# A change to a kernel

A Trainium2 kernel in raw Bass. Each change is traced through the code before it is run; then its result is given, and at the end why.

## The inputs

From the reference program:

~~~python
kernel_name = 'mk_decoder_postln_d1_seqx_r8_ea30e3'
~~~

The reference program's inputs, by name, type and shape:

~~~text
x: float32 [2, 256, 256]
ctx_2048: float32 [2, 512, 256]
mask_BxS2_ik0: int32 [2, 512]
L0_attn_W_in: float32 [256, 768]
L0_attn_b_in: float32 [768]
L0_attn_W_out: float32 [256, 256]
L0_attn_b_out: float32 [256]
L0_attn_gamma: float32 [256]
L0_attn_beta: float32 [256]
L0_xattn_Wq: float32 [256, 256]
L0_xattn_bq: float32 [256]
L0_xattn_Wk: float32 [256, 256]
L0_xattn_bk: float32 [256]
L0_xattn_Wv: float32 [256, 256]
L0_xattn_bv: float32 [256]
L0_xattn_Wo: float32 [256, 256]
L0_xattn_bo: float32 [256]
L0_xattn_ln_gamma: float32 [256]
L0_xattn_ln_beta: float32 [256]
L0_xattn_residual_scale: float32 []
L0_ffn_gate_w: float32 [704, 256]
L0_ffn_up_w: float32 [704, 256]
L0_ffn_down_w: float32 [256, 704]
L0_ffn_gate_s: float32 [704]
L0_ffn_up_s: float32 [704]
L0_ffn_down_s: float32 [256]
~~~

## The kernel

This version passes the check below. Parts that the changes do not touch are left out, as marked.

~~~python
from contextlib import ExitStack
import numpy as np
import concourse.bass as bass
from concourse import mybir
ALU = mybir.AluOpType
ACT = mybir.ActivationFunctionType
F32 = mybir.dt.float32
BF16 = mybir.dt.bfloat16
I32 = mybir.dt.int32
P = 128
B = 2
S = 256
T = 512
D = 256
ROT = D // 2
DC = D // P
TT = S // P
KT = T // P
NH = 16
HD = D // NH
HG = 4
NG = NH // HG
FC = 6
EPS = 1e-5
SCORE_SCALE = 1.0 / np.sqrt(HD)
# ... lines 26 to 29 left out
Q_PARTS = (0, 1, 2, 0, 1, 2, 0, 1)
K_PARTS = (0, 0, 0, 1, 1, 1, 2, 2)
C_GAMMA, C_BETA, C_BIN, C_BQ, C_BK, C_GS, C_US, C_RS = 0, 2, 4, 6, 8, 10, 16, 22
# ... lines 33 to 38 stand in the diff
        self.before = {}
        count = [0] * 8
        last = {}
        for name, banks in jobs:
            count[banks[0]] += 1
            self.at[name] = (banks, count[banks[0]])
            self.before[name] = []
            for k in banks:
                if k in last and last[k] not in self.before[name]:
                    self.before[name].append(last[k])
                last[k] = name
# ... lines 50 to 61 stand in the diff
        jobs += [(("scores", b, s), [2 * (s % 2), 2 * (s % 2) + 1]) for s in range(2)]
        for s in range(steps):
            if s + 2 < steps:
# ... lines 65 to 88 left out
    return Plan(jobs), [name for name, _ in jobs]
PLAN, ORDER = plan()
def decoder_layer(nc, x, ctx_t, mask_cols, cols, rows, rope_cos, rope_sin, w_in, w_out,
                  wq_t, wk_t, wv_t, wo_t, gate_t, up_t, down_t, out):
    with ExitStack() as stack:
        def sb(name, shape, dt=F32):
            return stack.enter_context(nc.sbuf_tensor(name, shape, dt))
        def sem(name):
            return stack.enter_context(nc.semaphore(name))
        def per_batch(name):
            return [sem(f"{name}{b}") for b in range(B)]
        w_in_sb = sb("w_in_sb", [P, DC, 3 * D])
        w_out_sb = sb("w_out_sb", [P, DC, D])
        wq_sb = sb("wq_sb", [P, DC, D])
        wk_sb = sb("wk_sb", [P, DC, D])
        wv_sb = sb("wv_sb", [P, DC, D])
        wo_sb = sb("wo_sb", [P, DC, D])
        gate_sb = sb("gate_sb", [P, DC, FC * P])
        up_sb = sb("up_sb", [P, DC, FC * P])
        down_sb = sb("down_sb", [P, FC, D])
        col = sb("col", [P, NCOL])
        row = sb("row", [P, NROW])
        cos = sb("cos", [P, TT, ROT])
        sin = sb("sin", [P, TT, ROT])
        mask_sb = sb("mask_sb", [P, B * KT], I32)
        mask_bias = sb("mask_bias", [P, B * KT])
        ident = sb("ident", [P, P])
        power = sb("power", [P, 4])
        res2 = sb("res2", [P, 2])
        x_sb = sb("x_sb", [P, B * TT, D])
        x2b = sb("x2b", [P, B * TT, D])
# ... lines 120 to 124 left out
        z = sb("z", [P, B * TT, D])
        z_t = sb("z_t", [P, DC, B * S])
        kv = sb("kv", [P, TT, 2, D])
        turned = sb("turned", [P, TT, 2, ROT])
        crossed = sb("crossed", [P, TT, 2, ROT])
        kv_prod = sb("kv_prod", [P, B, TT, D])
        squares = sb("squares", [P, TT, 2, D], BF16)
        norm_sq = sb("norm_sq", [P, B, TT, 2])
        norm_inv = sb("norm_inv", [P, B, TT, 2])
        pair_inv = sb("pair_inv", [P, B, TT])
        gate_a = sb("gate_a", [P, B, DC])
        aq_t = sb("aq_t", [P, DC, B * S])
        x1 = sb("x1", [P, B * TT, D])
# ... lines 138 to 151 stand in the diff
        total_inv = sb("total_inv", [P, TT, HG])
        ctx_out_t = sb("ctx_out_t", [P, DC, S])
        ctx_out = crossed[:].rearrange("p t a r -> p t (a r)")
# ... lines 155 to 168 stand in the diff
        const_ready = sem("const_ready")
        ident_ready = sem("ident_ready")
        mask_ready = sem("mask_ready")
# ... lines 172 to 176 left out
        pool_step = sem("pool_step")
        z_ready = per_batch("z_ready")
        crossed_ready = per_batch("crossed_ready")
# ... lines 180 to 188 stand in the diff
        clipped = sem("clipped")
        weights_used = sem("weights_used")
        final_ready = sem("final_ready")
        stored = sem("stored")
        def filled(*job):
            banks, n = PLAN.at[job]
            return bank_filled[banks[0]], n
        def taken(*job):
            banks, n = PLAN.at[job]
            return bank_taken[banks[0]], n
        def bank(*job):
            return PLAN.at[job][0][0]
        def full(*job):
            return bank_filled[bank(*job)], 1
        def take(*job):
            return bank_taken[bank(*job)], 1
        STEPS = NG * KT
        def used(n):
            if n % KT == KT - 1:
                return filled("pv", *divmod(n // KT, NG))
# ... lines 209 to 213 left out
        def _(sp):
            def by_chunk(a):
                return a.rearrange("(c p) n -> p c n", p=P)
            def batch(b, n):
# ... lines 218 to 264 stand in the diff
            sp.wait_ge(stored, 16 * B * TT)
        @block.gpsimd
        def _(pool):
            steps = [0]
            def link(ins):
                steps[0] += 1
                ins.then_inc(pool_step, 1)
                pool.wait_ge(pool_step, steps[0])
            nc.gpsimd.memset(power[:], -0.5).then_inc(const_ready, 1)
            link(nc.gpsimd.memset(ident[:], 0.0))
            nc.gpsimd.affine_select(out=ident[:], in_=ident[:], compare_op=ALU.not_equal, fill=1.0, base=0,
# ... lines 276 to 279 left out
                uses[0] += 1
                pool.wait_ge(var_ready, uses[0])
                nc.gpsimd.tensor_tensor(rstd[:, b, :], var_eps[:, b, :], power[:, 0:TT], ALU.pow).then_inc(rstd_ready, 1)
# ... lines 283 to 299 stand in the diff
                pool.wait_ge(*taken("kv", b, 1))
                if b > 0:
                    pool.wait_ge(prod_ready[b - 1], 2)
                for odd in range(2):
                    for t in range(TT):
                        last = nc.gpsimd.tensor_tensor(
                            crossed[:, t, :, odd::2], kv[:, t, :, 1 - odd:ROT:2],
                            sin[:, t, odd::2].unsqueeze(1).to_broadcast([P, 2, ROT // 2]), ALU.mult)
                last.then_inc(crossed_ready[b], 1)
            def norms(b):
                pool.wait_ge(norms_ready[b], 2 * TT)
                link(nc.gpsimd.tensor_tensor(norm_inv[:, b], norm_sq[:, b], power[:, 0:4].rearrange("p (a c) -> p a c", a=2), ALU.pow))
                nc.gpsimd.tensor_tensor(pair_inv[:, b], norm_inv[:, b, :, 0], norm_inv[:, b, :, 1], ALU.mult).then_inc(pair_ready[b], 1)
            cross_terms(0)
            norms(0)
# ... lines 315 to 323 stand in the diff
                pool.wait_ge(x1_ready[b], 2)
# ... lines 325 to 332 stand in the diff
                pool.wait_ge(var_ready, uses[0])
                link(nc.gpsimd.tensor_tensor(rstd[:, b, :], var_eps[:, b, :], power[:, 0:TT], ALU.pow))
                nc.gpsimd.tensor_tensor(rstd_rs[:, b, :], rstd[:, b, :],
                                        res2[:, 0:1].to_broadcast([P, TT]), ALU.mult).then_inc(rstd_ready, 1)
# ... lines 337 to 343 left out
                pool.wait_ge(var_ready, uses[0])
                nc.gpsimd.tensor_tensor(rstd[:, 1, t:t + 1], var_eps[:, 1, t:t + 1], power[:, 0:1], ALU.pow).then_inc(rstd_ready, 1)
        @block.scalar
# ... lines 347 to 362 stand in the diff
                    last = nc.scalar.activation(z_t[:, c, S * b:S * (b + 1)], ps[:, bank("zt", b), S * c:S * (c + 1)],
# ... lines 364 to 403 stand in the diff
                    kt = s % KT
                    e = exp_of(b, s)
                    act.wait_ge(*filled("scores", b, s))
                    if e > NE:
                        act.wait_ge(*used(e - NE - 1))
                    k0 = bank("scores", b, s)
                    nc.scalar.activation(weights[:, (e - 1) % NE], ps[:, k0:k0 + 2, :].rearrange("p a (h s) -> p (a h) s", h=2),
                                         ACT.Exp, scale=SCORE_SCALE,
                                         bias=mask_bias[:, b * KT + kt:b * KT + kt + 1]).then_inc(*take("scores", b, s))
# ... lines 413 to 418 stand in the diff
                pair[0] += 1
                if pair[0] > 2:
                    before = pair[0] - 3
                    act.wait_ge(*taken("up", before // (FC // 2), before % (FC // 2)))
                for i in range(2):
                    last = nc.scalar.activation(silu[:, (pair[0] - 1) % 2, i, :], ps[:, bank("gate", b, m), S * i:S * (i + 1)], ACT.Silu,
                                         scale=col[:, C_GS + 2 * m + i:C_GS + 2 * m + i + 1])
                last.then_inc(*take("gate", b, m))
# ... lines 427 to 432 left out
        def _(dve):
            steps = [0]
            def link(ins):
                steps[0] += 1
                ins.then_inc(dve_step, 1)
                dve.wait_ge(dve_step, steps[0])
            roots, root_of = [0], [0] * B
            def row_of(start, width=D):
                return row[:, start:start + width].unsqueeze(1).to_broadcast([P, TT, width])
            def moments(b, src, scale=None, eps=EPS, tiles=range(TT)):
# ... lines 443 to 445 left out
                link(last)
                for t in tiles:
                    last = nc.vector.bn_aggr(mean_var[:, b, t, :], stats[:, b, t, :])
                link(last)
                a, z_ = tiles[0], tiles[-1] + 1
                nc.vector.tensor_scalar(var_eps[:, b, a:z_], mean_var[:, b, a:z_, 1], 1.0 if scale is None else scale,
                                        eps, ALU.mult, ALU.add).then_inc(var_ready, 1)
                roots[0] += 1
                root_of[b] = roots[0]
            def normalise(b, src, dst, ready, factor=rstd, tiles=range(TT)):
                dve.wait_ge(rstd_ready, root_of[b])
                for t in tiles:
                    nc.vector.tensor_scalar(dst(t), src(t), mean_var[:, b, t, 0:1], factor[:, b, t:t + 1],
                                            ALU.subtract, ALU.mult).then_inc(ready, 1)
            for b in range(B):
                dve.wait_ge(loaded[f"x{b}"], 16)
                moments(b, lambda t: x_sb[:, TT * b + t, :])
                normalise(b, lambda t: x_sb[:, TT * b + t, :], lambda t: z[:, TT * b + t, :], z_ready[b])
            dve.wait_ge(loaded["mask"], 16)
            nc.vector.tensor_scalar(mask_bias[:], mask_sb[:], 0.5, MASKED, ALU.is_le, ALU.mult).then_inc(mask_ready, 1)
            dve.wait_ge(loaded["col"], 16)
            nc.vector.tensor_scalar(res2[:, 0:1], col[:, C_RS:C_RS + 1], 0.0, 0.3, ALU.max, ALU.min).then_inc(res_ready, 1)
            dve.wait_ge(res_ready, 1)
            nc.vector.tensor_tensor(res2[:, 1:2], res2[:, 0:1], res2[:, 0:1], ALU.mult).then_inc(res_ready, 1)
            dve.wait_ge(loaded["row"], 16)
            for t in range(B * TT):
# ... lines 472 to 490 stand in the diff
                nc.vector.tensor_tensor(kv_prod[:, b, :, 0:ROT], turned[:, :, 0, :], turned[:, :, 1, :], ALU.mult).then_inc(prod_ready[b], 1)
            def gate_queries(b):
                dve.wait_ge(*filled("a", b))
                nc.vector.tensor_scalar(gate_a[:, b, :], ps[:, bank("a", b), 0:DC], 0.5, 0.5,
                                        ALU.mult, ALU.add).then_inc(*take("a", b))
                dve.wait_ge(*taken("a", b))
                dve.wait_ge(*filled("aq", b))
                for c in range(DC):
                    last = nc.vector.tensor_scalar(aq_t[:, c, S * b:S * (b + 1)], ps[:, bank("aq", b), S * c:S * (c + 1)],
                                            col[:, C_BIN + c:C_BIN + c + 1], gate_a[:, b, c:c + 1],
                                            ALU.add, ALU.mult)
                last.then_inc(*take("aq", b))
            def v_bias(b, n):
                dve.wait_ge(*filled("v", b, n))
                dve.wait_ge(v_ones, b + 1)
                for i in range(2):
                    kt = b * KT + 2 * n + i
                    last = nc.vector.tensor_tensor(v_sb[:, kt, :, 0:HD],
                                            ps[:, bank("v", b, n), D * i:D * (i + 1)].rearrange("p (h d) -> p h d", d=HD),
                                            row[:, R_BV:R_BV + D].rearrange("p (h d) -> p h d", d=HD), ALU.add)
                last.then_inc(*take("v", b, n))
            def stream1_sum(b):
                h1 = x2b[:, TT * b:TT * (b + 1)]
                dve.wait_ge(*filled("y", b))
                nc.vector.tensor_tensor(h1, ps[:, bank("y", b), :].rearrange("p (t d) -> p t d", t=TT), h1,
                                        ALU.add).then_inc(*take("y", b))
                dve.wait_ge(*taken("y", b))
# ... lines 518 to 559 stand in the diff
                dve.wait_ge(*filled("pv", b, g))
                if n >= 2:
                    dve.wait_ge(*filled("pvt", *divmod(n - 2, NG)))
                nc.vector.tensor_copy(pv_sb[:, n % 2, :], ps[:, bank("pv", b, g), 0:S]).then_inc(*take("pv", b, g))
            def normalise_ctx(b, g):
                dve.wait_ge(*filled("pvt", b, g))
                t_view = ps[:, bank("pvt", b, g), 0:TT * P].rearrange("p (t h r) -> p t h r", t=TT, r=32)
                link(nc.vector.reciprocal(total_inv[:], t_view[:, :, :, HD]))
                for t in range(TT):
                    last = nc.vector.tensor_tensor(
                        ctx_out[:, t, g * HG * HD:(g + 1) * HG * HD].rearrange("p (h d) -> p h d", d=HD),
                        t_view[:, t, :, 0:HD], total_inv[:, t].unsqueeze(2).to_broadcast([P, HG, HD]), ALU.mult)
                last.then_inc(*take("pvt", b, g))
            def take_ctx(b, c):
                dve.wait_ge(*filled("ctxt", b, c))
                if b > 0:
                    dve.wait_ge(*filled("delta", b - 1))
                nc.vector.tensor_copy(ctx_out_t[:, c, :], ps[:, bank("ctxt", b, c), 0:S]).then_inc(*take("ctxt", b, c))
            def stream2_norm(b):
                dve.wait_ge(*filled("delta", b))
                nc.vector.tensor_tensor(delta, ps[:, bank("delta", b), :].rearrange("p (t d) -> p t d", t=TT),
                                        row_of(R_BO), ALU.add).then_inc(*take("delta", b))
                dve.wait_ge(*taken("delta", b))
                moments(b, lambda t: delta[:, t, :], scale=res2[:, 1:2])
            def stream2_sum(b):
                dve.wait_ge(rstd_ready, root_of[b])
                for t in range(TT):
                    last = nc.vector.tensor_scalar(delta[:, t, :], delta[:, t, :], mean_var[:, b, t, 0:1], rstd_rs[:, b, t:t + 1],
                                                   ALU.subtract, ALU.mult)
                link(last)
                link(nc.vector.tensor_tensor(delta, delta, row_of(R_LG), ALU.mult))
                dve.wait_ge(x1b_ready[b], 1)
                link(nc.vector.tensor_tensor(delta, delta, x1b[:, TT * b:TT * (b + 1)], ALU.add))
# ... lines 593 to 596 left out
            for b in range(B):
                for s in range(STEPS):
                    e = exp_of(b, s)
# ... lines 600 to 607 stand in the diff
                            take_pv(b, g)
                        elif b > 0:
# ... lines 610 to 627 left out
            def gated(b, m):
                dve.wait_ge(*filled("up", b, m))
                pair[0] += 1
                dve.wait_ge(*taken("gate", b, m))
                if b > 0:
                    dve.wait_ge(*filled("down", b - 1, TT - 1))
                for i in range(2):
                    last = nc.vector.scalar_tensor_tensor(out=hidden[:, 2 * m + i, :], in0=ps[:, bank("up", b, m), S * i:S * (i + 1)],
                                                   scalar=col[:, C_US + 2 * m + i:C_US + 2 * m + i + 1],
                                                   in1=silu[:, (pair[0] - 1) % 2, i, :], op0=ALU.mult,
                                                   op1=ALU.mult)
                last.then_inc(*take("up", b, m))
            def output(b, tiles):
                tiles = list(tiles)
                dve.wait_ge(*((x2_ready[B - 1], TT) if b == 0 else (final_ready, TT * b)))
                for t in tiles:
                    dve.wait_ge(*filled("down", b, t))
                    nc.vector.tensor_tensor(delta[:, t, :], ps[:, bank("down", b, t), 0:D], row[:, R_DS:R_DS + D],
                                            ALU.mult).then_inc(*take("down", b, t))
                dve.wait_ge(*taken("down", b, tiles[-1]))
# ... lines 648 to 665 left out
        def _(pe):
            done = []
            def begin(*job):
                assert ORDER[len(done)] == job, (ORDER[len(done)], job)
                done.append(job)
                for earlier in PLAN.before[job]:
                    pe.wait_ge(*taken(*earlier))
            def transposes(job, src, ready, need):
                begin(*job)
                pe.wait_ge(ready, need)
                for c in range(DC):
                    for t in range(TT):
                        last = nc.tensor.transpose(ps[:, bank(*job), S * c + P * t:S * c + P * (t + 1)],
                                                   src[:, TT * job[1] + t, P * c:P * (c + 1)], ident[:])
                last.then_inc(*full(*job))
            def k_proj(b, c):
# ... lines 682 to 685 left out
                last.then_inc(*full("k", b, c))
            def kv_proj(b, t):
                begin("kv", b, t)
                n = TT * b + t
                for i in range(DC):
                    last = nc.tensor.matmul(ps[:, bank("kv", b, t), :], z_t[:, i, P * n:P * (n + 1)],
                                            w_in_sb[:, i, D:3 * D], start=(i == 0), stop=(i == DC - 1))
                last.then_inc(*full("kv", b, t))
            def feature_proj(job, w, src):
                b = job[1]
                begin(*job)
                for c in range(DC):
                    for i in range(DC):
                        last = nc.tensor.matmul(ps[:, bank(*job), S * c:S * (c + 1)], w[:, i, P * c:P * (c + 1)],
                                                src[:, i, S * b:S * (b + 1)], start=(i == 0), stop=(i == DC - 1))
                last.then_inc(*full(*job))
            def token_proj(job, w, src, offset):
                begin(*job)
                for t in range(TT):
                    for i in range(DC):
                        last = nc.tensor.matmul(ps[:, bank(*job), D * t:D * (t + 1)],
                                                src[:, i, offset + P * t:offset + P * (t + 1)], w[:, i, :],
                                                start=(i == 0), stop=(i == DC - 1))
                last.then_inc(*full(*job))
            def similarity(b):
                begin("a", b)
                pe.wait_ge(prod_ready[b], 2)
                pe.wait_ge(pair_ready[b], 1)
                for c in range(DC):
                    for t in range(TT):
                        last = nc.tensor.matmul(ps[:, bank("a", b), c:c + 1], kv_prod[:, b, t, P * c:P * (c + 1)],
                                                pair_inv[:, b, t:t + 1], start=(t == 0), stop=(t == TT - 1))
                last.then_inc(*full("a", b))
            def y_proj(b):
                pe.wait_ge(*taken("aq", b))
                token_proj(("y", b), w_out_sb, aq_t, S * b)
            def q_proj(b):
# ... lines 723 to 758 stand in the diff
            def scores(b, s):
                g, kt = divmod(s, KT)
                begin("scores", b, s)
                k0 = bank("scores", b, s)
# ... lines 763 to 770 stand in the diff
                e = exp_of(b, s)
                if kt == 0:
                    begin("pv", b, g)
                pe.wait_ge(clipped, e)
                for j in range(HG):
                    last = nc.tensor.matmul(ps[32 * j:32 * (j + 1), bank("pv", b, g), 0:S],
                                            v_sb[:, b * KT + kt, g * HG + j, :], weights[:, (e - 1) % NE, j, :],
                                            start=(kt == 0), stop=(kt == KT - 1))
                last.then_inc(*(full("pv", b, g) if kt == KT - 1 else (weights_used, 1)))
            def transpose_pv(b, g):
                n = b * NG + g
                begin("pvt", b, g)
                pe.wait_ge(*taken("pv", b, g))
                for t in range(TT):
                    last = nc.tensor.transpose(ps[:, bank("pvt", b, g), P * t:P * (t + 1)],
                                               pv_sb[:, n % 2, P * t:P * (t + 1)], ident[:])
                last.then_inc(*full("pvt", b, g))
            def transpose_ctx(b, c):
                begin("ctxt", b, c)
                pe.wait_ge(*taken("pvt", b, 2 * c))
                pe.wait_ge(*taken("pvt", b, 2 * c + 1))
                for t in range(TT):
                    last = nc.tensor.transpose(ps[:, bank("ctxt", b, c), P * t:P * (t + 1)],
                                               ctx_out[:, t, P * c:P * (c + 1)], ident[:])
                last.then_inc(*full("ctxt", b, c))
            def out_proj(b):
                pe.wait_ge(*taken("ctxt", b, 0))
                pe.wait_ge(*taken("ctxt", b, 1))
# ... lines 799 to 805 stand in the diff
                scores(b, 0)
                scores(b, 1)
# ... lines 808 to 825 left out
            def inner(kind, w, b, m):
                begin(kind, b, m)
                for i in range(2):
                    f = 2 * m + i
                    for c in range(DC):
                        last = nc.tensor.matmul(ps[:, bank(kind, b, m), S * i:S * (i + 1)], w[:, c, P * f:P * (f + 1)],
                                                x2_t[:, c, S * b:S * (b + 1)], start=(c == 0), stop=(c == DC - 1))
                last.then_inc(*full(kind, b, m))
            def down(b, t):
                begin("down", b, t)
                for f in range(FC):
                    pe.wait_ge(*taken("up", b, f // 2))
                    last = nc.tensor.matmul(ps[:, bank("down", b, t), 0:D], hidden[:, f, P * t:P * (t + 1)],
                                            down_sb[:, f, :], start=(f == 0), stop=(f == FC - 1))
                last.then_inc(*full("down", b, t))
            pe.wait_ge(loaded["gate"], 16)
            pe.wait_ge(loaded["up"], 16)
            pe.wait_ge(*taken("x2t", 0))
# ... lines 844 to 851 left out
            pe.wait_ge(loaded["down"], 16)
# ... lines 853 to 855 left out
            pe.wait_ge(*taken("x2t", 1))
# ... lines 857 to 910 left out
~~~

## The check

Each version is built for the chip and then run in the instruction-level simulator with its race detector on. The run must end, and the outputs must be finite and agree with the reference within bounds. A version can fail by a data race, a semaphore race, a deadlock, NaN or inf, wrong values, a read of memory that it has not written, or a refusal by the build. The simulator fills memory that was never written with NaN and refuses most reads of bytes that still belong to an earlier tile.

## Change 1, to the kernel above

~~~diff
--- before.py
+++ after.py
@@ -33,6 +33,9 @@
 NCOL = 23
 R_BKV, R_BOUT, R_BV, R_BO, R_LG, R_LB, R_DS = 0, 512, 768, 1024, 1280, 1536, 1792
 NROW = 2048
+WARM_UP = 40
+def head_slot(h):
+    return h % (NH // DC) * DC + h // (NH // DC)
 class Plan:
     def __init__(self, jobs):
         self.at = {}
@@ -50,12 +53,10 @@
 def plan():
     jobs = [
         (("zt", 0), [0]), (("kv", 0, 0), [1]), (("kv", 0, 1), [2]), (("zt", 1), [3]), (("aq", 0), [4]),
-        (("kv", 1, 0), [5]), (("kv", 1, 1), [6]), (("aq", 1), [7]),
-        (("k", 0, 0), [0]), (("a", 0), [3]), (("k", 0, 1), [1]), (("y", 0), [2]),
-        (("a", 1), [3]), (("v", 0, 0), [5]), (("y", 1), [6]),
-        (("x1t", 0), [0]), (("v", 0, 1), [1]), (("q", 0), [2]),
-        (("x1t", 1), [3]), (("k", 1, 0), [4]), (("q", 1), [5]), (("k", 1, 1), [7]),
-        (("v", 1, 0), [6]), (("v", 1, 1), [4]),
+        (("kv", 1, 0), [5]), (("kv", 1, 1), [6]), (("a", 0), [0]), (("aq", 1), [7]), (("y", 0), [1]),
+        (("k", 0, 0), [2]), (("a", 1), [3]), (("k", 0, 1), [0]), (("x1t", 0), [5]), (("y", 1), [6]),
+        (("q", 0), [4]), (("v", 0, 0), [7]), (("v", 0, 1), [1]), (("x1t", 1), [3]), (("q", 1), [5]),
+        (("k", 1, 0), [2]), (("k", 1, 1), [0]), (("v", 1, 0), [6]), (("v", 1, 1), [7]),
     ]
     for b in range(B):
         steps = NG * KT
@@ -138,14 +139,12 @@
         x1b = sb("x1b", [P, B * TT, D])
         x1_t = sb("x1_t", [P, DC, B * S])
         ctx_sb = sb("ctx_sb", [P, DC, B * T])
-        k_f = sb("k_f", [P, DC, T])
         k_rest = sb("k_rest", [P, DC, T])
         k_part = [sb(f"k_part{i}", [P, DC, T], BF16) for i in range(3)]
-        q_f = sb("q_f", [P, DC, S])
         q_rest = sb("q_rest", [P, DC, S])
         q_part = [sb(f"q_part{i}", [P, DC, S], BF16) for i in range(3)]
-        k_stack = sb("k_stack", [P, NH, B * T], BF16)
-        q_stack = sb("q_stack", [P, NH, B * S], BF16)
+        k_stack = sb("k_stack", [P, B, NH, T], BF16)
+        q_stack = sb("q_stack", [P, B, NH, S], BF16)
         v_sb = sb("v_sb", [P, B * KT, NH, 32])
         weights = sb("weights", [P, NE, HG, S])
         pv_sb = sb("pv_sb", [P, 2, S])
@@ -155,14 +154,14 @@
         delta = turned[:].rearrange("p t a r -> p t (a r)")
         x2 = x2b[:]
         x2_t = z_t[:]
-        silu = k_f[:].rearrange("p c (a s) -> p c a s", a=2)
+        silu = k_rest[:].rearrange("p c (a s) -> p c a s", a=2)
         hidden = ctx_sb[:].rearrange("p c (f s) -> p (c f) s", s=S)[:, 0:FC]
         final = z[:]
         ps = stack.enter_context(nc.psum_tensor("ps", [P, 8, 512], F32))
         q_scratch = nc.dram_tensor("q_scratch", (B, 3, HD, NH, S), BF16, kind="Internal").ap()
         k_scratch = nc.dram_tensor("k_scratch", (B, 3, HD, NH, T), BF16, kind="Internal").ap()
         loaded = {n: sem(f"loaded_{n}") for n in
-                  ("x0", "x1", "col", "row", "late_row", "cos", "sin", "mask", "ctx0", "ctx1", "wk", "wv", "w_in", "w_out",
+                  ("x0", "x1", "col", "row", "late_row", "cos", "sin", "mask", "ctx0", "ctx1", "wk", "wv", "w_kv", "w_q", "w_out",
                    "wq", "wo", "gate", "up", "down")}
         bank_filled = [sem(f"bank_filled{k}") for k in range(8)]
         bank_taken = [sem(f"bank_taken{k}") for k in range(8)]
@@ -180,9 +179,10 @@
         prod_ready = per_batch("prod_ready")
         norms_ready, pair_ready = per_batch("norms_ready"), per_batch("pair_ready")
         x1_ready, x1b_ready, x2_ready = per_batch("x1_ready"), per_batch("x1b_ready"), per_batch("x2_ready")
-        kpart_ready, krest_ready = per_batch("kpart_ready"), per_batch("krest_ready")
+        k1_ready, krest_ready = per_batch("k1_ready"), per_batch("krest_ready")
         k2_ready, k3_ready = per_batch("k2_ready"), per_batch("k3_ready")
-        qpart_ready = per_batch("qpart_ready")
+        q1_ready, qrest_ready = per_batch("q1_ready"), per_batch("qrest_ready")
+        q2_ready, q3_ready = per_batch("q2_ready"), per_batch("q3_ready")
         k_stored = [[sem(f"k_stored{b}{i}") for i in range(3)] for b in range(B)]
         q_stored = [[sem(f"q_stored{b}{i}") for i in range(3)] for b in range(B)]
         k_stacked, q_stacked = per_batch("k_stacked"), per_batch("q_stacked")
@@ -218,47 +218,59 @@
                 return slice(n * b, n * (b + 1))
             x_v = x.rearrange("(t p) d -> p t d", p=P)
             sp.dma_start(x_sb[:, batch(0, TT)], x_v[:, batch(0, TT)]).then_inc(loaded["x0"], 16)
-            sp.dma_start(w_in_sb[:], by_chunk(w_in)).then_inc(loaded["w_in"], 16)
+            sp.dma_start(w_in_sb[:, :, D:], by_chunk(w_in)[:, :, D:]).then_inc(loaded["w_kv"], 16)
             sp.dma_start(x_sb[:, batch(1, TT)], x_v[:, batch(1, TT)]).then_inc(loaded["x1"], 16)
             sp.dma_start(row[:, 0:R_BV], rows[:, 0:R_BV].to_broadcast([P, R_BV])).then_inc(loaded["row"], 16)
             sp.dma_start(cos[:], rope_cos.rearrange("(t p) d -> p t d", p=P)).then_inc(loaded["cos"], 16)
             sp.dma_start(sin[:], rope_sin.rearrange("(t p) d -> p t d", p=P)).then_inc(loaded["sin"], 16)
+            sp.dma_start(w_in_sb[:, :, 0:D], by_chunk(w_in)[:, :, 0:D]).then_inc(loaded["w_q"], 16)
+            sp.dma_start(w_out_sb[:], by_chunk(w_out)).then_inc(loaded["w_out"], 16)
             sp.dma_start(wk_sb[:], by_chunk(wk_t)).then_inc(loaded["wk"], 16)
             sp.dma_start(ctx_sb[:, :, batch(0, T)], by_chunk(ctx_t)[:, :, batch(0, T)]).then_inc(loaded["ctx0"], 16)
-            sp.dma_start(w_out_sb[:], by_chunk(w_out)).then_inc(loaded["w_out"], 16)
+            sp.dma_start(wq_sb[:], by_chunk(wq_t)).then_inc(loaded["wq"], 16)
             sp.dma_start(wv_sb[:], by_chunk(wv_t)).then_inc(loaded["wv"], 16)
             sp.dma_start(row[:, R_BV:], rows[:, R_BV:].to_broadcast([P, NROW - R_BV])).then_inc(loaded["late_row"], 16)
-            sp.dma_start(wq_sb[:], by_chunk(wq_t)).then_inc(loaded["wq"], 16)
             sp.dma_start(ctx_sb[:, :, batch(1, T)], by_chunk(ctx_t)[:, :, batch(1, T)]).then_inc(loaded["ctx1"], 16)
             sp.dma_start(wo_sb[:], by_chunk(wo_t)).then_inc(loaded["wo"], 16)
             sp.dma_start(gate_sb[:], by_chunk(gate_t)).then_inc(loaded["gate"], 16)
             sp.dma_start(up_sb[:], by_chunk(up_t)).then_inc(loaded["up"], 16)
             sp.dma_start(down_sb[:], by_chunk(down_t)).then_inc(loaded["down"], 16)
-            def store_part(scratch, part, i, stored_, b):
-                for c in range(DC):
-                    sp.dma_start(scratch[b, i, :, NH // DC * c:NH // DC * (c + 1)].rearrange("d h t -> h d t"),
-                                 part[i][:, c]).then_inc(stored_[b][i], 16)
-            def move_k(b):
-                for i, ready in enumerate([(kpart_ready[b], 2), (k2_ready[b], 1), (k3_ready[b], 1)]):
-                    sp.wait_ge(*ready)
-                    store_part(k_scratch, k_part, i, k_stored, b)
-                for n, i in enumerate(K_PARTS):
-                    sp.wait_ge(k_stored[b][i], 16 * DC)
-                    sp.dma_start(k_stack[HD * n:HD * (n + 1), :, batch(b, T)], k_scratch[b, i]).then_inc(k_stacked[b], 16)
-            def move_q(b):
+            def store_part(scratch, part, i, b, stored_):
+                sp.dma_start(scratch[b, i].rearrange("d (h c) t -> h d (c t)", c=DC),
+                             part[i][:].rearrange("p c t -> p (c t)")).then_inc(stored_[b][i], 16)
+            def store_k(b, i):
+                sp.wait_ge(*[(k1_ready[b], DC), (k2_ready[b], 1), (k3_ready[b], 1)][i])
+                store_part(k_scratch, k_part, i, b, k_stored)
+            def store_q(b, i):
+                sp.wait_ge([q1_ready, q2_ready, q3_ready][i][b], 1)
+                store_part(q_scratch, q_part, i, b, q_stored)
+            def stack_k(b, i):
+                n, blocks = K_PARTS.index(i), K_PARTS.count(i)
+                sp.wait_ge(k_stored[b][i], 16)
+                sp.dma_start(k_stack[HD * n:HD * (n + blocks), b].rearrange("p h t -> p (h t)"),
+                             k_scratch[b, i].rearrange("d h t -> d (h t)").unsqueeze(0).to_broadcast(
+                                 [blocks, HD, NH * T])).then_inc(k_stacked[b], 16)
+            def stack_q(b):
                 for i in range(3):
-                    sp.wait_ge(qpart_ready[b], i + 1)
-                    store_part(q_scratch, q_part, i, q_stored, b)
-                for i in range(3):
-                    sp.wait_ge(q_stored[b][i], 16 * DC)
+                    sp.wait_ge(q_stored[b][i], 16)
                 for n in range(0, len(Q_PARTS), 3):
                     parts = Q_PARTS[n:n + 3]
-                    sp.dma_start(q_stack[HD * n:HD * (n + len(parts)), :, batch(b, S)],
-                                 q_scratch[b, 0:len(parts)].rearrange("i d h t -> (i d) h t")).then_inc(q_stacked[b], 16)
-            move_k(0)
-            move_q(0)
-            move_q(1)
-            move_k(1)
+                    sp.dma_start(q_stack[HD * n:HD * (n + len(parts)), b].rearrange("p h t -> p (h t)"),
+                                 q_scratch[b, 0:len(parts)].rearrange("i d h t -> (i d) (h t)")).then_inc(q_stacked[b], 16)
+            for b in range(B):
+                for i in range(3):
+                    (store_k if b == 0 else store_q)(b, i)
+                if b == 0:
+                    stack_k(b, 0)
+                for i in range(3):
+                    (store_q if b == 0 else store_k)(b, i)
+                if b == 0:
+                    stack_k(b, 1)
+                    stack_k(b, 2)
+                stack_q(b)
+                if b > 0:
+                    for i in range(3):
+                        stack_k(b, i)
             for n in range(B * TT):
                 sp.wait_ge(final_ready, n + 1)
                 sp.dma_start(out[n * P:(n + 1) * P, :], final[:, n, :]).then_inc(stored, 16)
@@ -283,17 +295,6 @@
             inverse_root(0)
             inverse_root(1)
             nc.gpsimd.memset(v_sb[:, 0:KT], 1.0).then_inc(v_ones, 1)
-            def k_remainder(b, n):
-                if n == 0:
-                    pool.wait_ge(kpart_ready[b], 2)
-                    pool.wait_ge(*taken("k", b, 0))
-                    pool.wait_ge(*taken("k", b, 1))
-                    nc.gpsimd.tensor_tensor(k_rest[:], k_f[:], k_part[0][:], ALU.subtract).then_inc(krest_ready[b], 1)
-                else:
-                    pool.wait_ge(k2_ready[b], 1)
-                    if b > 0:
-                        pool.wait_ge(k_stored[b - 1][2], 16 * DC)
-                    nc.gpsimd.tensor_tensor(k_part[2][:], k_rest[:], k_part[1][:], ALU.subtract).then_inc(k3_ready[b], 1)
             def cross_terms(b):
                 pool.wait_ge(loaded["sin"], 16)
                 pool.wait_ge(*taken("kv", b, 0))
@@ -315,9 +316,7 @@
             cross_terms(1)
             norms(1)
             nc.gpsimd.memset(v_sb[:, KT:2 * KT], 1.0).then_inc(v_ones, 1)
-            k_remainder(0, 0)
             inverse_root(0)
-            k_remainder(0, 1)
             inverse_root(1)
             pool.wait_ge(loaded["late_row"], 16)
             for b in range(B):
@@ -325,8 +324,6 @@
                 nc.gpsimd.tensor_tensor(x1b[:, TT * b:TT * (b + 1)], x1[:, TT * b:TT * (b + 1)],
                                         row[:, R_LB:R_LB + D].unsqueeze(1).to_broadcast([P, TT, D]),
                                         ALU.add).then_inc(x1b_ready[b], 1)
-            k_remainder(1, 0)
-            k_remainder(1, 1)
             pool.wait_ge(res_ready, 2)
             def after_cross(b):
                 uses[0] += 1
@@ -347,16 +344,31 @@
         def _(act):
             act.dma_start(col[:], cols).then_inc(loaded["col"], 16)
             act.dma_start(mask_sb[:], mask_cols).then_inc(loaded["mask"], 16)
-            def k_bias(b, c):
+            def k_first(b, c):
                 act.wait_ge(*filled("k", b, c))
                 if b > 0:
-                    act.wait_ge(krest_ready[b - 1], 1)
-                nc.scalar.activation(k_f[:, c, :], ps[:, bank("k", b, c), :], ACT.Identity,
-                                     bias=col[:, C_BK + c:C_BK + c + 1]).then_inc(*take("k", b, c))
-                act.wait_ge(*taken("k", b, c))
-                if b > 0:
-                    act.wait_ge(k_stored[b - 1][0], 16 * DC)
-                nc.scalar.activation(k_part[0][:, c, :], k_f[:, c, :], ACT.Copy).then_inc(kpart_ready[b], 1)
+                    act.wait_ge(k_stored[b - 1][0], 16)
+                nc.scalar.activation(k_part[0][:, c, :], ps[:, bank("k", b, c), :], ACT.Identity,
+                                     bias=col[:, C_BK + c:C_BK + c + 1]).then_inc(k1_ready[b], 1)
+            def k_second(b):
+                act.wait_ge(*taken("k", b, 0))
+                act.wait_ge(*taken("k", b, 1))
+                if b > 0:
+                    act.wait_ge(k_stored[b - 1][1], 16)
+                nc.scalar.activation(k_part[1][:], k_rest[:], ACT.Copy).then_inc(k2_ready[b], 1)
+            def q_first(b):
+                act.wait_ge(*filled("q", b))
+                if b > 0:
+                    act.wait_ge(q_stored[b - 1][0], 16)
+                for c in range(DC):
+                    last = nc.scalar.activation(q_part[0][:, c, :], ps[:, bank("q", b), S * c:S * (c + 1)], ACT.Identity,
+                                                bias=col[:, C_BQ + c:C_BQ + c + 1])
+                last.then_inc(q1_ready[b], 1)
+            def q_second(b):
+                act.wait_ge(*taken("q", b))
+                if b > 0:
+                    act.wait_ge(q_stored[b - 1][1], 16)
+                nc.scalar.activation(q_part[1][:], q_rest[:], ACT.Copy).then_inc(q2_ready[b], 1)
             def z_scale(b):
                 act.wait_ge(*filled("zt", b))
                 for c in range(DC):
@@ -364,40 +376,37 @@
                                                 ACT.Identity, scale=col[:, C_GAMMA + c:C_GAMMA + c + 1],
                                                 bias=col[:, C_BETA + c:C_BETA + c + 1])
                 last.then_inc(*take("zt", b))
-            def square_norms(b):
-                if b > 0:
+            def square_norms(b, t):
+                if b > 0 and t == 0:
                     act.wait_ge(norms_ready[b - 1], 2 * TT)
-                for t in range(TT):
-                    act.wait_ge(*taken("kv", b, t))
-                    for n in range(2):
-                        nc.scalar.activation(squares[:, t, n, :], kv[:, t, n, :], ACT.Square,
-                                             accum_out=norm_sq[:, b, t, n:n + 1]).then_inc(norms_ready[b], 1)
+                act.wait_ge(*taken("kv", b, t))
+                for n in range(2):
+                    nc.scalar.activation(squares[:, t, n, :], kv[:, t, n, :], ACT.Square,
+                                         accum_out=norm_sq[:, b, t, n:n + 1]).then_inc(norms_ready[b], 1)
             def copy_t(job, b, dst):
                 act.wait_ge(*filled(job, b))
                 nc.scalar.activation(dst[:, :, S * b:S * (b + 1)],
                                      ps[:, bank(job, b), :].rearrange("p (c s) -> p c s", c=DC), ACT.Copy).then_inc(*take(job, b))
-            def q_bias(b):
-                act.wait_ge(*filled("q", b))
-                if b > 0:
-                    act.wait_ge(qpart_ready[b - 1], 3)
-                for c in range(DC):
-                    last = nc.scalar.activation(q_f[:, c, :], ps[:, bank("q", b), S * c:S * (c + 1)], ACT.Identity,
-                                         bias=col[:, C_BQ + c:C_BQ + c + 1])
-                last.then_inc(*take("q", b))
             nc.scalar.preload_act_table(ACT.Exp)
             act.wait_ge(loaded["col"], 16)
             z_scale(0)
+            square_norms(0, 0)
             z_scale(1)
-            square_norms(0)
-            square_norms(1)
-            k_bias(0, 0)
-            k_bias(0, 1)
+            square_norms(0, 1)
+            square_norms(1, 0)
+            square_norms(1, 1)
+            k_first(0, 0)
+            k_first(0, 1)
             copy_t("x1t", 0, x1_t)
-            q_bias(0)
+            k_second(0)
+            q_first(0)
+            q_second(0)
             copy_t("x1t", 1, x1_t)
-            k_bias(1, 0)
-            q_bias(1)
-            k_bias(1, 1)
+            q_first(1)
+            q_second(1)
+            k_first(1, 0)
+            k_first(1, 1)
+            k_second(1)
             act.wait_ge(mask_ready, 1)
             for b in range(B):
                 for s in range(STEPS):
@@ -413,6 +422,7 @@
                     if b == 1 and s == 15:
                         copy_t("x2t", 0, x2_t)
             nc.scalar.preload_act_table(ACT.Silu)
+            act.wait_ge(k3_ready[1], 1)
             pair = [0]
             def silus(b, m):
                 act.wait_ge(*filled("gate", b, m))
@@ -472,19 +482,20 @@
                 last = nc.vector.scalar_tensor_tensor(out=x2b[:, t], in0=x_sb[:, t], scalar=2.0,
                                                       in1=row[:, R_BOUT:R_BOUT + D], op0=ALU.mult, op1=ALU.add)
             link(last)
-            def first_attention(b):
-                for t in range(TT):
-                    dve.wait_ge(*filled("kv", b, t))
-                    if b > 0 and t == 0:
-                        dve.wait_ge(norms_ready[b - 1], 2 * TT)
-                    nc.vector.tensor_tensor(kv[:, t].rearrange("p a d -> p (a d)"), ps[:, bank("kv", b, t), :],
-                                            row[:, R_BKV:R_BKV + 2 * D], ALU.add).then_inc(*take("kv", b, t))
+            def kv_bias(b, t):
+                dve.wait_ge(*filled("kv", b, t))
+                if b > 0 and t == 0:
+                    dve.wait_ge(norms_ready[b - 1], 2 * TT)
+                nc.vector.tensor_tensor(kv[:, t].rearrange("p a d -> p (a d)"), ps[:, bank("kv", b, t), :],
+                                        row[:, R_BKV:R_BKV + 2 * D], ALU.add).then_inc(*take("kv", b, t))
+            def cosine_terms(b):
                 dve.wait_ge(*taken("kv", b, 0))
                 dve.wait_ge(*taken("kv", b, 1))
                 for t in range(TT):
                     nc.vector.tensor_tensor(turned[:, t], kv[:, t, :, 0:ROT],
                                             cos[:, t].unsqueeze(1).to_broadcast([P, 2, ROT]), ALU.mult)
                 nc.vector.tensor_tensor(kv_prod[:, b, :, ROT:], kv[:, :, 0, ROT:], kv[:, :, 1, ROT:], ALU.mult).then_inc(prod_ready[b], 1)
+            def products(b):
                 dve.wait_ge(prod_ready[b], 1)
                 dve.wait_ge(crossed_ready[b], 1)
                 link(nc.vector.tensor_tensor(turned[:], turned[:], crossed[:], ALU.add))
@@ -518,42 +529,61 @@
                 moments(b, lambda t: x2b[:, TT * b + t, :])
             def stream1_norm(b):
                 normalise(b, lambda t: x2b[:, TT * b + t, :], lambda t: x1[:, TT * b + t, :], x1_ready[b])
-            def k_second(b):
-                dve.wait_ge(krest_ready[b], 1)
-                if b > 0:
-                    dve.wait_ge(k_stored[b - 1][1], 16 * DC)
+            def k_remainder(b, c):
+                dve.wait_ge(k1_ready[b], c + 1)
+                if b > 0:
                     dve.wait_ge(k3_ready[b - 1], 1)
-                nc.vector.tensor_copy(k_part[1][:], k_rest[:]).then_inc(k2_ready[b], 1)
-            def split_q(b):
-                dve.wait_ge(*taken("q", b))
-                if b > 0:
-                    dve.wait_ge(q_stored[b - 1][0], 16 * DC)
-                nc.vector.tensor_copy(q_part[0][:], q_f[:]).then_inc(qpart_ready[b], 1)
-                dve.wait_ge(qpart_ready[b], 1)
-                link(nc.vector.tensor_tensor(q_rest[:], q_f[:], q_part[0][:], ALU.subtract))
-                if b > 0:
-                    dve.wait_ge(q_stored[b - 1][1], 16 * DC)
-                nc.vector.tensor_copy(q_part[1][:], q_rest[:]).then_inc(qpart_ready[b], 1)
-                dve.wait_ge(qpart_ready[b], 2)
-                if b > 0:
-                    dve.wait_ge(q_stored[b - 1][2], 16 * DC)
-                nc.vector.tensor_tensor(q_part[2][:], q_rest[:], q_part[1][:], ALU.subtract).then_inc(qpart_ready[b], 1)
+                nc.vector.scalar_tensor_tensor(out=k_rest[:, c], in0=ps[:, bank("k", b, c), :],
+                                               scalar=col[:, C_BK + c:C_BK + c + 1], in1=k_part[0][:, c],
+                                               op0=ALU.add, op1=ALU.subtract).then_inc(*take("k", b, c))
+            def k_third(b):
+                dve.wait_ge(k2_ready[b], 1)
+                if b > 0:
+                    dve.wait_ge(k_stored[b - 1][2], 16)
+                nc.vector.tensor_tensor(k_part[2][:], k_rest[:], k_part[1][:], ALU.subtract).then_inc(k3_ready[b], 1)
+            def q_remainder(b):
+                dve.wait_ge(q1_ready[b], 1)
+                if b > 0:
+                    dve.wait_ge(q3_ready[b - 1], 1)
+                for c in range(DC):
+                    last = nc.vector.scalar_tensor_tensor(out=q_rest[:, c], in0=ps[:, bank("q", b), S * c:S * (c + 1)],
+                                                          scalar=col[:, C_BQ + c:C_BQ + c + 1], in1=q_part[0][:, c],
+                                                          op0=ALU.add, op1=ALU.subtract)
+                last.then_inc(*take("q", b))
+            def q_third(b):
+                dve.wait_ge(q2_ready[b], 1)
+                if b > 0:
+                    dve.wait_ge(q_stored[b - 1][2], 16)
+                nc.vector.tensor_tensor(q_part[2][:], q_rest[:], q_part[1][:], ALU.subtract).then_inc(q3_ready[b], 1)
             dve.wait_ge(loaded["cos"], 16)
-            first_attention(0)
-            first_attention(1)
+            kv_bias(0, 0)
+            kv_bias(0, 1)
+            cosine_terms(0)
+            products(0)
+            kv_bias(1, 0)
+            kv_bias(1, 1)
+            cosine_terms(1)
             gate_queries(0)
+            products(1)
             stream1_sum(0)
+            stream1_norm(0)
             gate_queries(1)
-            stream1_norm(0)
-            k_second(0)
+            k_remainder(0, 0)
+            k_remainder(0, 1)
+            stream1_sum(1)
+            k_third(0)
+            q_remainder(0)
+            stream1_norm(1)
+            q_third(0)
             dve.wait_ge(loaded["late_row"], 16)
             v_bias(0, 0)
-            stream1_sum(1)
             v_bias(0, 1)
-            stream1_norm(1)
-            split_q(0)
-            split_q(1)
+            q_remainder(1)
+            q_third(1)
+            k_remainder(1, 0)
+            k_remainder(1, 1)
             v_bias(1, 0)
+            k_third(1)
             v_bias(1, 1)
             def take_pv(b, g):
                 n = b * NG + g
@@ -600,8 +630,6 @@
                     dve.wait_ge(*taken("scores", b, s))
                     w = weights[:, (e - 1) % NE].rearrange("p h s -> p (h s)")
                     nc.vector.tensor_scalar(w, w, E_HIGH, E_LOW, ALU.min, ALU.max).then_inc(clipped, 1)
-                    if b == 0 and s == 2:
-                        k_second(1)
                     g = s // KT - 1
                     if s % KT == 0:
                         if g >= 0:
@@ -723,36 +751,39 @@
                 pe.wait_ge(*taken("x1t", b))
                 feature_proj(("q", b), wq_sb, x1_t)
             pe.wait_ge(ident_ready, 1)
+            for _ in range(WARM_UP):
+                nc.tensor.transpose(ps[:, 7, 0:P], ident[:], ident[:])
             transposes(("zt", 0), z, z_ready[0], 2)
-            pe.wait_ge(loaded["w_in"], 16)
+            pe.wait_ge(loaded["w_kv"], 16)
             pe.wait_ge(*taken("zt", 0))
             kv_proj(0, 0)
             kv_proj(0, 1)
             transposes(("zt", 1), z, z_ready[1], 2)
+            pe.wait_ge(loaded["w_q"], 16)
             feature_proj(("aq", 0), w_in_sb, z_t)
             pe.wait_ge(*taken("zt", 1))
             kv_proj(1, 0)
             kv_proj(1, 1)
+            similarity(0)
             feature_proj(("aq", 1), w_in_sb, z_t)
+            pe.wait_ge(loaded["w_out"], 16)
+            y_proj(0)
             pe.wait_ge(loaded["wk"], 16)
             pe.wait_ge(loaded["ctx0"], 16)
             k_proj(0, 0)
-            similarity(0)
+            similarity(1)
             k_proj(0, 1)
-            pe.wait_ge(loaded["w_out"], 16)
-            y_proj(0)
-            similarity(1)
+            transposes(("x1t", 0), x1, x1_ready[0], 2)
+            y_proj(1)
+            pe.wait_ge(loaded["wq"], 16)
+            q_proj(0)
             pe.wait_ge(loaded["wv"], 16)
             token_proj(("v", 0, 0), wv_sb, ctx_sb, 0)
-            y_proj(1)
-            transposes(("x1t", 0), x1, x1_ready[0], 2)
             token_proj(("v", 0, 1), wv_sb, ctx_sb, S)
-            pe.wait_ge(loaded["wq"], 16)
-            q_proj(0)
             transposes(("x1t", 1), x1, x1_ready[1], 2)
+            q_proj(1)
             pe.wait_ge(loaded["ctx1"], 16)
             k_proj(1, 0)
-            q_proj(1)
             k_proj(1, 1)
             token_proj(("v", 1, 0), wv_sb, ctx_sb, T)
             token_proj(("v", 1, 1), wv_sb, ctx_sb, T + S)
@@ -763,8 +794,8 @@
                 for j in range(HG):
                     h = g * HG + j
                     last = nc.tensor.matmul(ps[:, k0 + j // 2, S * (j % 2):S * (j % 2 + 1)],
-                                            k_stack[:, h, T * b + P * kt:T * b + P * (kt + 1)],
-                                            q_stack[:, h, S * b:S * (b + 1)], start=True, stop=True)
+                                            k_stack[:, b, head_slot(h), P * kt:P * (kt + 1)],
+                                            q_stack[:, b, head_slot(h), :], start=True, stop=True)
                 last.then_inc(*full("scores", b, s))
             def weigh(b, s):
                 g, kt = divmod(s, KT)
@@ -799,7 +830,7 @@
                 token_proj(("delta", b), wo_sb, ctx_out_t, 0)
             pe.wait_ge(loaded["wo"], 16)
             for b in range(B):
-                pe.wait_ge(k_stacked[b], 16 * len(K_PARTS))
+                pe.wait_ge(k_stacked[b], 16 * 3)
                 pe.wait_ge(q_stacked[b], 16 * 3)
                 pe.wait_ge(*taken("v", b, 0))
                 pe.wait_ge(*taken("v", b, 1))
~~~

### Trace

1. The hunks in order.
   - `WARM_UP` and `head_slot` are new.
   - The plan reorders the pre-attention jobs and changes their banks.
   - `k_f` and `q_f` go. `k_stack`/`q_stack` become `[P, B, NH, T]` and `[P, B, NH, S]`, and `silu` aliases `k_rest`.
   - `w_in` splits into `w_kv` and `w_q`. `k1_ready`, `q1_ready`, `q2_ready` and `q3_ready` are new.
   - SP gets a new load order, one-DMA part stores, broadcast stack loads and a new issue order.
   - Pool loses `k_remainder`.
   - ACT gets `k_first`, `k_second`, `q_first`, `q_second`, split `square_norms`, and a `k3_ready[1]` wait before the silus.
   - DVE gets `kv_bias`/`cosine_terms`/`products`, remainders straight from PSUM, `k_third`/`q_third` and a new order.
   - PE gets warm-up transposes, a new order, new stack indices and `16 * 3` in place of `16 * len(K_PARTS)`.

2. Does `begin`'s assertion hold? The PE calls run zt0, kv00, kv01, zt1, aq0, kv10, kv11, a0, aq1, y0, k00, a1, k01, x1t0, y1, q0, v00, v01, x1t1, q1, k10, k11, v10, v11. The plan lists the same names in the same order.

3. Bank chains from the plan:
   - 0: zt0, a0, k01, k11
   - 1: kv00, y0, v01
   - 2: kv01, k00, k10
   - 3: zt1, a1, x1t1
   - 4: aq0, q0
   - 5: kv10, x1t0, q1
   - 6: kv11, y1, v10
   - 7: aq1, v00, v11

   Each `begin` waits for `taken` of the previous holder. Each job still has one `full` and one `take`, so the counts fit.

4. Can DVE's new order deadlock with PE?
   - DVE does `kv_bias(0,*)`, `cosine_terms(0)`, `products(0)`, `kv_bias(1,*)`, `cosine_terms(1)`, then `gate_queries(0)`. That needs a0, which PE reaches after kv11; a0 needs `prod_ready[0]` 2 and `pair_ready[0]`, both already fed.
   - `products(1)` needs Pool's `cross_terms(1)`, released by `prod_ready[0]` 2.
   - `stream1_sum(0)` needs y0, which needs `taken("aq", 0)`, given in `gate_queries(0)`.
   - `stream1_norm(0)` needs Pool's third root. No remainder job now stands before it.
   - `gate_queries(1)` needs a1, behind k00 on bank 2, whose earlier holder kv01 is taken.
   - `k_remainder(0,1)` needs k01 on bank 0 after a0, which is taken.
   - `stream1_sum(1)` needs y1, behind x1t0, and x1t0 needs `x1_ready[0]` 2, already produced.
   - The first half therefore advances.

5. The second half.
   - `k_third(0)` needs ACT's `k_second(0)`, which needs both k takes; DVE gave them earlier. ACT's preceding `copy_t("x1t", 0, x1_t)` has its source filled.
   - `q_remainder(0)` needs q0 on bank 4, free since aq0. `q_third(0)` needs `q_second(0)`, after that take.
   - x1t1 needs `x1_ready[1]` from `stream1_norm(1)`, issued before. v00 and v01 sit on banks 7 and 1, both already taken.
   - `q_remainder(1)`, then `k_remainder(1,0)` and `(1,1)` follow PE's q1, k10, k11. `k_third(1)` needs only ACT and `k_stored[0][2]`. v10 and v11 then have free banks.
   - No cycle forms.

6. ACT interleaving: `square_norms(0, 0)` waits on kv00's take before `z_scale(1)`. kv00 needs zt0's take, not zt1's. `square_norms(1, 0)` needs `norms_ready[0]` 4, which ACT has issued by then, and kv10's take, for which DVE waits on the same 4. Progress is possible.

7. `kv` reuse: `kv_bias(1, 0)` overwrites `kv[:, 0]`. DVE has already waited for `crossed_ready[0]` and `norms_ready[0]` 4, so Pool's and ACT's reads are over. `turned` is rewritten by `cosine_terms(1)` after its waits on the takes of kv10 and kv11, which DVE's `kv_bias(1, *)` gives after `products(0)`; `gate_queries(0)` in between does not touch it. `products(1)` starts with `prod_ready[b], 1`, covering the read after write.

8. PSUM sharing of a k bank by two readers: could ACT and DVE collide? ACT's activation on bank 2 signals `k1_ready`, and DVE waits `c + 1` before reading; ACT alone increments, in c order. For q, `q1_ready` comes from the last of two activations, and DVE reads only after. The bank returns to PE by DVE's take, after both reads. The Trainium skill's page on PSUM makes simultaneous reads of one bank × quadrant an error, and these waits exclude it.

9. Operands of `k_remainder`: `in0` is fp32 PSUM, the only PSUM input; `in1` is `k_part[0][:, c]` in SBUF bf16 at partition 0; the scalar is a `col` column, and DVE waited for `loaded["col"]`. The value is (ps + bias) − part 0, the same split as before.

10. Reuse of the k buffers for b = 1.
    - `k_first(1,0)` rewrites `k_part[0]` after `k_stored[0][0]` 16; DVE's b = 0 read is covered by ACT's `k_second(0)` waits on both takes.
    - `k_remainder(1,c)` rewrites `k_rest` after `k3_ready[0]`, which follows ACT's `k2_ready[0]` and thus its read.
    - `k_second(1)` rewrites `k_part[1]` after takes that DVE gave past `k3_ready[0]`, plus `k_stored[0][1]`.
    - `k_third(1)` waits `k_stored[0][2]`.

11. q likewise: `q_first(1)` follows `q_second(0)`, which waited for q0's take; `q_remainder(1)` waits `q3_ready[0]`; `q_second(1)` waits q1's take and `q_stored[0][1]`; `q_third(1)` waits `q_stored[0][2]`. Each overwrite is ordered after the former reads.

12. Does `silu` on `k_rest` race? The last reader is DVE's `k_third(1)`, and ACT waits `k3_ready[1], 1` before any silu. ACT's own read came earlier.

13. Store layout: `"d (h c) t -> h d (c t)"` with c = 2 gives [8, 16, 1024] for k; the source is [128, 1024]. Partition 16h' + d, chunk c holds head 8c + h' and lands at slot 2h' + c. `head_slot(8c + h')` = 2h' + c, so PE's lookup agrees. c and t merge because slot stride T is contiguous with t. One DMA per part makes 16 the full count, and every printed wait reads 16.

14. Stack loads: `K_PARTS.index` and `count` give (0,3), (3,3), (6,2), covering partitions 0–47, 48–95, 96–127. The source [blocks, 16, 8192] pairs with [16·blocks, 8192] in order; a repeated source is allowed by the Trainium skill's DMA page. For q the starts 0, 3, 6 give 48, 48 and 32 partitions. Three DMAs reach 48 = `16 * 3`, the total, so no partial count passes. Each waits for its part's store.

15. SP order: stores (0, k), stack k part 0, stores (0, q), stacks, then q and k of b = 1. SP waits for k1, k2, k3, q1, q2, q3 for b = 0, then q before k for b = 1, and ACT and DVE each give their own signals in that order. No engine waits on a later SP item.

16. Weights: kv uses columns D to 3D behind `w_kv`; aq uses 0 to D behind `w_q`. `wq` and `w_out` waits precede q0 and y0. No printed use of `w_in` is left.

17. Warm-up: 40 fp32 transposes write bank 7 after `ident_ready`; nobody reads them. aq1 then starts with `start=True` on PE, whose writes land in issue order. Space shrinks by 6 KiB per partition.

18. Weighing: no failure was found. The riskiest access is DVE's PSUM read in `k_remainder`, closed by `dve.wait_ge(k1_ready[b], c + 1)`. What remains is the builder's handling of the broadcast DMA with unequal dimension splits, and the left-out lines. The forecast is a pass.

Verdict before the run: it passes the check (chance of passing: 86 in 100).

### Result

The version passed the check.

## Why change 1 passed

A near version deadlocked:

~~~text
DeadlockException: Deadlock detected!
simulate(): machine quiescent with 22 timeline(s) still parked — deadlock:
  core 0 I-168: parked on SemWait { wait: SyncWait { sync_type: semaphore, id: 141, ant_name: Some("var_ready"), wait_mode: sem_ge_imm, wait_value: Some(4), wait_reg: None }, receive_overhead_ns: 35 }
  core 0 I-228: parked on SemWait { wait: SyncWait { sync_type: semaphore, id: 124, ant_name: Some("bank_filled4"), wait_mode: sem_ge_imm, wait_value: Some(2), wait_reg: None }, receive_overhead_ns: 8 }
[cut]
~~~

From that version to this one:

~~~diff
--- before.py
+++ after.py
@@ -48,10 +48,10 @@
             self.before[name] = []
             for k in banks:
-                if k in last and last[k] not in self.before[name] and last[k] != ("warm",):
+                if k in last and last[k] not in self.before[name]:
                     self.before[name].append(last[k])
                 last[k] = name
 def plan():
     jobs = [
-        (("warm",), [7]), (("zt", 0), [0]), (("kv", 0, 0), [1]), (("kv", 0, 1), [2]), (("zt", 1), [3]), (("aq", 0), [4]),
+        (("zt", 0), [0]), (("kv", 0, 0), [1]), (("kv", 0, 1), [2]), (("zt", 1), [3]), (("aq", 0), [4]),
         (("kv", 1, 0), [5]), (("kv", 1, 1), [6]), (("a", 0), [0]), (("aq", 1), [7]), (("y", 0), [1]),
         (("k", 0, 0), [2]), (("a", 1), [3]), (("k", 0, 1), [0]), (("x1t", 0), [5]), (("y", 1), [6]),
@@ -752,8 +752,6 @@
                 feature_proj(("q", b), wq_sb, x1_t)
             pe.wait_ge(ident_ready, 1)
-            begin("warm")
             for _ in range(WARM_UP):
-                last = nc.tensor.transpose(ps[:, bank("warm"), 0:P], ident[:], ident[:])
-            last.then_inc(*full("warm"))
+                nc.tensor.transpose(ps[:, 7, 0:P], ident[:], ident[:])
             transposes(("zt", 0), z, z_ready[0], 2)
             pe.wait_ge(loaded["w_kv"], 16)
~~~

The riskiest place is bank 7's semaphore count. `Plan` gives each job a number with `count[banks[0]] += 1`, and `taken` waits for that number, so every planned job must be taken once. This rule comes from the code. Here the warm-up transposes write `ps[:, 7, 0:P]` outside the plan, so bank 7 runs aq1 = 1, v00 = 2, v11 = 3, and each has a take.

The near version planned `("warm",)` on bank 7. It incremented `bank_filled7` through `full("warm")`, and no printed line took the bank. Skipping `("warm",)` in `before` removed one wait but left the count, so `taken("aq", 1)` became `bank_taken7` ≥ 2 while aq1's take brings it to 1.

PE likely parks there, in `y_proj(1)`; its own line is cut. The printed lines fit. Without y1, `stream1_sum(1)` never makes the fourth `var_ready`, so Pool waits for 4. PE never reaches q0, the second job on bank 4, so `q_first(0)` waits for `bank_filled4` ≥ 2.

On overwriting, PE alone writes bank 7 until aq1, which begins with `start=True`; the PSUM page says PE writes land in issue order.

The trace in hindsight. The forecast was right. Step 3 decided it: bank 7 holds aq1, v00, v11, and "Each job still has one `full` and one `take`". Step 17 correctly kept the warm-up out of the handshake, but neither step tied it to the count. Step 4 follows y1 without its wait `taken("aq", 1)`, the one that breaks in the near version.

Step 16 is false as worded: "No printed use of `w_in` is left". `by_chunk(w_in)` still feeds both loads; only the key `loaded["w_in"]` is gone. Step 7 misplaces `gate_queries(0)`: it does not run between `products(0)` and `cosine_terms(1)` but after `cosine_terms(1)` and before `products(1)`, as step 4 lists. Its conclusion about `turned` still holds.

Recounted and sound: 6 KiB saved, 48/48/32 partitions, `16 * 3` = 48. The pass settles step 18's doubts, the broadcast DMA and the left-out lines, for the build and the simulator only; a chip run is not run.

To carry over. When dummy work is added on a PSUM bank whose semaphores are counted from a job plan, check that every planned job has both its fill and its take. Dropping the wait on a job does not remove it from the count.
